# A change to a kernel

A Trainium2 kernel in raw Bass. Each change is traced through the code before it is run; then its result is given, and at the end why.

## The inputs

From the reference program:

~~~python
kernel_name = 'mk_xattn_ffn_d1_seqx_r2_6bf6b0'
~~~

The reference program's inputs, by name, type and shape:

~~~text
x: float32 [32, 512, 512]
ctx_1024: float32 [32, 512, 512]
L0_ffn_W_exp: float32 [512, 2048]
L0_ffn_b_exp: float32 [2048]
L0_ffn_up_weights: float32 [11, 1024, 2, 2]
L0_ffn_up_bias: float32 [2048]
L0_ffn_down_weights: float32 [11, 1024, 2, 2]
L0_ffn_W_con: float32 [2048, 512]
L0_ffn_b_con: float32 [512]
L0_ffn_down_bias: float32 [512]
~~~

## The kernel

This version passes the check below. Parts that the changes do not touch are left out, as marked.

~~~python
import concourse.bass as bass
from concourse import mybir
from contextlib import ExitStack
def xattn_ffn_program(nc, x_in, ctx_in, w_exp, b_exp, up_w, up_bias, down_w, w_con, b_con, down_bias, out):
    f32 = mybir.dt.float32
    f32r = mybir.dt.float32r
    i32 = mybir.dt.int32
    ALU = mybir.AluOpType
    ACT = mybir.ActivationFunctionType
    P = 128
    B, S, D = x_in.shape
    H = w_exp.shape[1]
    KD = D // P
    KH = H // P
# ... lines 15 to 17 left out
    E = P // KH
    R = P // E
# ... lines 20 to 31 left out
    NX = 16
# ... lines 33 to 53 left out
    with es:
        def sb(name, shape, dt=f32, stack=es):
            return stack.enter_context(nc.sbuf_tensor(name, shape, dt))
        def sem(name):
            return es.enter_context(nc.semaphore(name))
# ... lines 59 to 64 left out
        LX = sb("LX", [P, 2, KH, P], stack=fold)
# ... lines 66 to 107 left out
        ident = sb("ident", [P, P])
        scr = sb("scr", [P, 8 * P])
        carry = sb("carry", [P, D // Q])
        keep = sb("keep", [P, T + 1], i32)
        st1 = sb("st1", [P, J, 6])
        mv1 = sb("mv1", [P, J, 2])
        ve1 = sb("ve1", [P, J])
        rstd1 = sb("rstd1", [P, J])
        st2 = sb("st2", [P, J, 6])
        mv2 = sb("mv2", [P, J, 2])
        ve2 = sb("ve2", [P, J])
        rstd2 = sb("rstd2", [P, J])
        neg_half = sb("neg_half", [P, J])
        wait_pad = sb("wait_pad", [P, J + 1])
        eps = sb("eps", [P, J])
        gelu_bias = sb("gelu_bias", [P, KH])
        hc_up = scr[:, 0:HIGH * PAIRS * 4].rearrange("p (s m e) -> p s m e", s=HIGH, m=PAIRS)
        same_e = scr[:, 128:128 + E]
        bias_rows = scr[0:2 * KH, 256:256 + P]
        bcol = scr[:, 384:384 + 2 * KH]
        yb = scr[:, 448:448 + KH]
        ybt = scr[:, 512:512 + 4 * PAIRS].rearrange("p (e m) -> p e m", e=4)
        high_half = scr[:, 640:640 + R * KH // 2]
        high_full = scr[:, 768:768 + R * KH]
        bias_tmp = kvT[:, :, :].rearrange("p b i -> p (b i)")
        gelu_even = scr[:, 576:576 + KH]
        rank_matrix = scr[:, 768:768 + P]
        def rank_major(a):
            return a.rearrange("p (e r) -> p r e", e=E)
        def flat(a):
            return a.rearrange("p a b -> p (a b)")
        low_src = [flat(Z[:, 0:8, :]), flat(wcon[:, 8:16, :])]
        low_parts = [csrc_a[:, :], csrc_b[:, :]]
        low_rows = [a.rearrange("k (s n) -> k s n", s=2)
                    for a in (Z[0:KH, 8, 0:4 * P], flat(LX[:, 1, 0:4, :])[0:KH])]
        low_lanes = [flat(a)[0:KH, 0:6 * P].rearrange("k (n m) -> k n m", m=P)
                     for a in (Z[:, 14:16, :], wcon[:, 0:2, :])]
        top_src = [flat(Z[:, 10:12, :]), flat(WT[:, 8:10, :])]
        top_parts = [parts_up[:, :], csrc_a[:, 8 * P:16 * P]]
        top_choice = flat(HX[:, 0, 0:8, :]).rearrange("p (o b m) -> p o b m", o=4, b=2)
        part_choice = flat(HX[:, 0, 8:12, :]).rearrange("p (s b m) -> p s b m", s=2, b=2)
        high_src = [flat(HX[:, 1, 0:8, :]), flat(HX[:, 1, 8:16, :])]
# ... lines 150 to 161 stand in the diff
        ctx_loaded = [sem("ctxa_loaded"), sem("ctxb_loaded")]
        out_stored = sem("out_stored")
        last_stored = sem("last_stored")
        ident_zero = sem("ident_zero")
        ident_ready = sem("ident_ready")
        sel_zero = sem("sel_zero")
        sel_ready = sem("sel_ready")
        const_ready = sem("const_ready")
        const_base = sem("const_base")
        neg_ready = sem("neg_ready")
        mask_ready = sem("mask_ready")
        sel_rounded = sem("sel_rounded")
        parts_zeroed = [sem("parts_up_zeroed"), sem("parts_dn_zeroed")]
        coef_hi = sem("coef_hi")
        coef_lo = sem("coef_lo")
        coef_spread = sem("coef_spread")
        path_product = sem("path_product")
        low_matrix_ready = sem("low_matrix_ready")
        high_matrix_ready = sem("high_matrix_ready")
        bcol_turned = sem("bcol_turned")
        bcol_kept = sem("bcol_kept")
        bias_low = sem("bias_low")
        yb_kept = sem("yb_kept")
        yb_step = sem("yb_step")
        gelu_even_ready = sem("gelu_even_ready")
        rank_matrix_ready = sem("rank_matrix_ready")
        gelu_ranked = sem("gelu_ranked")
        gelu_bias_ready = sem("gelu_bias_ready")
        fold_made = sem("fold_made")
        fold_kept = {"act": sem("fold_kept_act"), "dve": sem("fold_kept_dve")}
        hi_split = sem("hi_split")
        neg_ident_ready = sem("neg_ident_ready")
        hi_taken = sem("hi_taken")
        bias_row_ready = sem("bias_row_ready")
        high_loaded = [sem("high_up_loaded"), sem("high_dn_loaded")]
        HIGH_LOADS = KH - 1
        wsum_ready = sem("wsum_ready")
        top_spread = sem("top_spread")
        top_zeroed = sem("top_zeroed")
        top_sel_ready = sem("top_sel_ready")
        sel_padded = sem("sel_padded")
        lanes_ready = sem("lanes_ready")
# ... lines 204 to 289 left out
        PLAIN = range(len(WHOLE), PARTED[0])
        def low_part(dn, stage, lane):
            rows, off, n = src_place(stage)
            return low_parts[dn][lane:lane + rows, off:off + n].rearrange("q (b x) -> q b x", b=2)
        def low_whole(dn, stage):
            rows, off, n = src_place(stage)
            return low_src[dn][0:rows, off:off + n].rearrange("q (x b) -> q b x", b=2)
        def parts_zero(dn):
            first, last = src_place(PARTED[0])[1], sum(src_place(PARTED[-1])[1:])
            return low_parts[dn][:, first:last].bitcast(f32)
        def spreads(dn, stage):
            return dn * (LOWS + HIGH) + stage + 1
        SPREAD_ORDER = (list(range(LOWS + HIGH)), [*range(PARTED[0]), *range(LOWS, LOWS + HIGH), *PARTED])
        def spread_count(dn, stage):
            return dn * (LOWS + HIGH) + SPREAD_ORDER[dn].index(stage) + 1
        UP_DONE = LOWS + HIGH
        ALL_DONE = 2 * UP_DONE
        def path_stage(eng, cur, prev, coef, stage):
            lanes, outer = coef.shape[0], coef.shape[1]
            return eng.tensor_tensor(out=cur.rearrange("p (o a l) -> p o a l", o=outer, a=2),
                                     in0=prev.rearrange("p (o l) -> p o l", o=outer).unsqueeze(2)
                                     .to_broadcast([lanes, outer, 2, 1 << stage]), in1=coef, op=ALU.mult)
        def top_part(dn, lane):
            return top_parts[dn][lane:lane + 4].rearrange("q (b x) -> q b x", b=2)
        def top_whole(dn):
            return top_src[dn][0:4].rearrange("q (x b) -> q b x", b=2)
        TOP_PLACE = ((4, 0, 1, 2), (0, 1, 2, 3))
        TOPS = len(TOP_PLACE[0])
        TOP_FREED = (None, PARTED[0] - 1, PARTED[0], LOWS - 1)
        def w1_columns(w, r):
            return w[:, :, :, r * E:(r + 1) * E].rearrange("p k c e -> p c k e")
        Zd = Z[:, :, :].rearrange("p a b -> p (a b)").rearrange("p (c h) -> p c h", c=KD)
        def kept(kind, i, bank):
            whole = bank[:, :]
            if kind == "WT":
                return WT[:, i, :], whole
            if kind == "low_up":
                return low_folded[:, i, :], whole
            if kind == "high_up":
                return w1_columns(W1f, i), whole.rearrange("p (c k e) -> p c k e", c=KD, e=E)
            if kind == "turn_high":
                return HX[:, 1, 4 * i:4 * i + 4, :].rearrange("p a b -> p (a b)"), whole
            if kind == "high_dn":
# ... lines 333 to 339 stand in the diff
            assert kind == "back"
            return wcon[:, i, :], whole
        def w2_slot(i):
            slot = W2_USE[i][0]
            if slot in W2_W1F:
                return w2s[:, W2_W1F[slot]:W2_W1F[slot] + 2, :]
            if slot in W2_DIRECT:
                par, kk = W2_DIRECT[slot]
                return w2r[:, par, kk, :, :]
            if slot == W2_APART:
                return w2s[:, 1:NP + 2:NP, :]
            return w2x[:, W2_NEXT_X[slot], :, :]
        def w2_space_free(eng, i):
            slot, use = W2_USE[i]
            if use:
                eng.wait_ge(w2_stored[slot], use * NX)
            elif slot in W2_W1F:
                eng.wait_ge(w1_lo, NG * (W2_W1F[slot] % NP + 1))
            elif slot == W2_APART:
                eng.wait_ge(w1_lo, NG)
            elif slot == 5:
                eng.wait_ge(w1_lo, NG * (NP - 1))
            elif slot == 12:
                eng.wait_ge(w1_lo, NG * NP)
        def wait_w2_stored(eng, k):
            slot, use = W2_USE[W2_ORDER.index(k)]
            eng.wait_ge(w2_stored[slot], (use + 1) * NX)
        def w1_stage(n, g):
            m0, m1 = GROUPS[g]
            if n % 2:
                return w1r[:, m0:m1, :, :]
            pos, first = ((6, 0), (6, 2), (4, 0))[g]
            return xop[:, pos, :, :, :].rearrange("p v c n -> p (v c n)").rearrange("p (m a n) -> p m a n", m=4, a=2)\
                [:, first:first + m1 - m0, :, :]
        def w1_store_of(n, g):
            return w1_stored[n % 2][g], n // 2
        def w1_group(n, g):
            p = W1_ORDER[n]
            if g == 0:
                return W1f[:, p, :, :].rearrange("p (m c) n -> p m (c n)", m=2)
            if g == 1:
                return W1f[:, p + NP, 2:4, :].rearrange("p (m c) n -> p m (c n)", m=1)
            return stmp[:, n % 2, :, :]
# ... lines 383 to 403 left out
        def load_high(eng, weights, dn):
            for b in range(HIGH):
                rows, off, n = src_place(b)
                top = KH >> (b + 1)
                src = weights[LOW + b].rearrange("(i l e n) x y -> i e l (n x y)", i=top, e=E, n=R)
                dst = high_src[dn][0:rows, off:off + n].rearrange("q (l n) -> q l n", l=1 << b)
                for i in range(top):
                    eng.dma_start(dst[i * E:(i + 1) * E], src[i]).then_inc(high_loaded[dn], NX)
# ... lines 412 to 423 left out
        def _(sp):
# ... lines 425 to 442 left out
            up_src = up_dram.rearrange("k (e r) d -> (k e) (r d)", e=E)
# ... lines 444 to 448 left out
            wcon_src = w_con.rearrange("(k e r) d -> (k e) (r d)", e=E, r=R)
# ... lines 450 to 556 left out
            end = U - 1
            for j in range(J):
                store_last_row(sp, j, (0, 1))
            sp.wait_ge(out_stored, end * (2 * G * NX) + J * G * NX)
            sp.wait_ge(last_stored, G * NX)
        @block.gpsimd
        def _(pool):
            nc.gpsimd.memset(ident[:, :], 0.0).then_inc(ident_zero, 1)
            pool.wait_ge(ident_zero, 1)
            nc.gpsimd.affine_select(out=ident[:, :], in_=ident[:, :], compare_op=ALU.not_equal, fill=1.0, base=0,
                                    pattern=[[-1, P]], channel_multiplier=1).then_inc(ident_ready, 1)
            pool.wait_ge(sel_zero, 1)
            def choose(a, stage):
                rows = (P // 2) >> stage
                for bit in range(2):
                    v = a[0:rows, bit, :].rearrange("q (a b) -> q a b", b=1 << stage)
                    nc.gpsimd.affine_select(out=v, in_=v, compare_op=ALU.not_equal, fill=1.0, base=bit,
                                            pattern=[[-1, P >> stage], [0, 1 << stage]], channel_multiplier=2)\
                        .then_inc(sel_ready, 1)
            def choose_high(b):
                top = KH >> (b + 1)
                for bit in range(2):
                    v = sel[0:E * top, b, bit, :].rearrange("q (i t l e) -> q i t l e", t=2, l=1 << b, e=E)[:, :, bit]
                    nc.gpsimd.affine_select(out=v, in_=v, compare_op=ALU.not_equal, fill=1.0, base=0,
                                            pattern=[[-E, top], [0, 1 << b], [-1, E]], channel_multiplier=1)\
                        .then_inc(sel_ready, 1)
            nc.gpsimd.memset(sel_parts[:, :, :, :].bitcast(f32), 0.0).then_inc(sel_padded, 1)
            nc.gpsimd.memset(top_sel[:, :, :, :].bitcast(f32), 0.0).then_inc(sel_padded, 1)
            pool.wait_ge(sel_zero, 2)
            for stage in reversed(PARTED):
                choose(part_choice[:, stage - PARTED[0]], stage)
            v = top_choice[0:Q].rearrange("q o b (h m) -> q o b h m", h=2)
            for bit in range(2):
                nc.gpsimd.affine_select(out=v[:, :, bit, bit, :], in_=v[:, :, bit, bit, :], compare_op=ALU.not_equal,
                                        fill=1.0, base=0, pattern=[[-1, 4], [0, P // 2]], channel_multiplier=1)\
                    .then_inc(top_sel_ready, 1)
            for stage in reversed(PLAIN):
                choose(sel[:, HIGH + stage - PLAIN[0]], stage)
            load_coefs(pool, down_w, 1)
            nc.gpsimd.memset(parts_zero(1), 0.0).then_inc(parts_zeroed[1], 1)
            load_high(pool, down_w, 1)
            for b in range(HIGH):
# ... lines 599 to 605 stand in the diff
            nc.gpsimd.memset(top_parts[1].bitcast(f32), 0.0).then_inc(top_zeroed, 1)
            def high_matrix(dn):
                pool.wait_ge(path_product, ALL_DONE if dn else UP_DONE)
                pool.wait_ge(mask_ready, 1)
                if dn:
                    pool.wait_ge(coef_spread, ALL_DONE)
                nc.gpsimd.tensor_tensor(
                    out=HX[:, dn, :, :].rearrange("p r (k e) -> p r k e", e=E),
                    in0=high_full.rearrange("p (r k) -> p r k", r=R).unsqueeze(3).to_broadcast([P, R, KH, E]),
                    in1=same_e.unsqueeze(1).unsqueeze(1).to_broadcast([P, R, KH, E]), op=ALU.mult)\
                    .then_inc(high_matrix_ready, 1)
            def rstd_rows(t):
                pool.wait_ge(mean1_ready, t * J + J)
                nc.gpsimd.tensor_tensor(out=ve1[:, :], in0=mv1[:, :, 1], in1=eps[:, :], op=ALU.add).then_inc(eps1_added, 1)
                pool.wait_ge(eps1_added, t + 1)
                nc.gpsimd.tensor_tensor(out=rstd1[:, :], in0=ve1[:, :], in1=neg_half[:, :], op=ALU.pow)\
                    .then_inc(rstd1_ready, 1)
            def rstd_gated(t, js=range(J)):
                for j in js:
                    pool.wait_ge(mean2_ready, t * J + (j + 1))
                    nc.gpsimd.tensor_tensor(out=ve2[:, j:j + 1], in0=mv2[:, j, 1:2], in1=eps[:, j:j + 1], op=ALU.add)\
                        .then_inc(eps2_added, 1)
                    pool.wait_ge(eps2_added, t * J + (j + 1))
                    nc.gpsimd.tensor_tensor(out=rstd2[:, j:j + 1], in0=ve2[:, j:j + 1], in1=neg_half[:, j:j + 1],
                                            op=ALU.pow).then_inc(rstd2_ready, 1)
            def add_bias(t, h, x, js=range(J)):
                for j in js:
                    pool.wait_ge(xn_ready, t * J + (j + 1))
                    nc.gpsimd.tensor_tensor(out=x[:, J * h + j, :], in0=x[:, J * h + j, :], in1=bias_row[:, :],
                                            op=ALU.add).then_inc(bias_added, 1)
            def weight_sums(n):
                p = W1_ORDER[n]
                a11, a12 = w1_group(n, 0)[:, 0, :], w1_group(n, 0)[:, 1, :]
                a21 = W1f[:, p + NP, 0:2, :].rearrange("p c n -> p (c n)")
                a22 = w1_group(n, 1)[:, 0, :]
                s2, s1, s3, s4 = (stmp[:, n % 2, i, :] for i in range(4))
                wait(pool, w1_lo, (n - 1) * NG)
                nc.gpsimd.tensor_tensor(out=s1, in0=a21, in1=a22, op=ALU.add).then_inc(wsum_ready, 1)
                pool.wait_ge(wsum_ready, 4 * n + 1)
                nc.gpsimd.tensor_tensor(out=s2, in0=s1, in1=a11, op=ALU.subtract).then_inc(wsum_ready, 1)
                nc.gpsimd.tensor_tensor(out=s3, in0=a11, in1=a21, op=ALU.subtract).then_inc(wsum_ready, 1)
                pool.wait_ge(wsum_ready, 4 * n + 3)
# ... lines 648 to 663 left out
            weight_sums(5)
            rstd_gated(1, (3,))
            weight_sums(6)
            weight_sums(7)
            pool.wait_ge(bias_row_ready, 1)
            add_bias(1, 1, xs[0], (0, 1))
            add_bias(1, 1, xs[0], (2, 3))
            pool.wait_ge(coef_loaded, NX)
            pool.wait_ge(yb_kept, 1)
            n = 0
            def step(ins):
                nonlocal n
                n += 1
                ins.then_inc(yb_step, 1)
            for bit in range(HIGH):
                v = yb.rearrange("p (h s l) -> p h s l", s=2, l=1 << bit)
                c = hc_up[:, bit, :, :].rearrange("p (h l) e -> p h l e", l=1 << bit)
                tt = ybt.rearrange("p e (h l) -> p e h l", l=1 << bit)
                if n:
                    pool.wait_ge(yb_step, n)
                for e in range(4):
                    step(nc.gpsimd.tensor_tensor(out=tt[:, e], in0=v[:, :, e % 2, :], in1=c[:, :, :, e], op=ALU.mult))
                pool.wait_ge(yb_step, n)
                for o in range(2):
                    step(nc.gpsimd.tensor_tensor(out=v[:, :, o, :], in0=tt[:, 2 * o], in1=tt[:, 2 * o + 1], op=ALU.add))
            pool.wait_ge(yb_step, n)
            nc.gpsimd.tensor_tensor(out=gelu_even, in0=yb, in1=bcol[:, KH:2 * KH], op=ALU.add)\
                .then_inc(gelu_even_ready, 1)
            pool.wait_ge(m_done, NM)
            add_bias(0, 0, xs[0])
            def body(u, x):
                for h in range(2):
                    rstd_rows(u * 2 + h)
                    rstd_gated(u * 2 + h)
                    add_bias(u * 2 + h, h, x)
            for u in range(1, U):
                body(u, xs[u % 2])
            end = U - 1
            pool.wait_ge(ya_out, U * J)
            for g in range(G):
                pool.dma_start(out_rows[g, end * 2], xs[end % 2][Q * g:Q * g + Q, 0:J, :]).then_inc(last_stored, NX)
        @block.scalar
# ... lines 706 to 713 stand in the diff
                if kind == "low_dn":
                    act.wait_ge(fold_made, n + 1)
                    w2_space_free(act, i)
                    act.activation(w2_slot(i)[:, 0, :], bank[:, :], ACT.Copy).then_inc(hi_split, 1)
                    if i % 2:
                        act.wait_ge(hi_taken, i // 2 + 1)
                        act.activation(w2_slot(i - 1)[:, 1, :], ps_f[(n - 1) % 3][:, :], ACT.Copy)\
                           .then_inc(fold_kept["act"], 1)
                elif FOLD[n][2] == "act":
                    act.wait_ge(fold_made, n + 1)
                    act.activation(*kept(kind, i, bank), ACT.Copy).then_inc(fold_kept["act"], 1)
            def square(u, h):
                act.wait_ge(ctx_loaded[h], (u + 1) * (G * NX))
                act.activation(ctx_rows_of(h), ctx_rows_of(h), ACT.Square).then_inc(squared, 1)
            def coefs_hi(dn, stage):
                act.wait_ge(low_loaded[dn], LOW_LOADS * NX)
                act.wait_ge(parts_zeroed[dn], 1)
# ... lines 731 to 737 stand in the diff
                for g in groups:
                    if g == 2:
                        act.wait_ge(wsum_ready, 4 * n + 4)
                    stored, count = w1_store_of(n, g)
                    wait(act, stored, count * NX)
                    act.activation(w1_stage(n, g)[:, :, 0, :], w1_group(n, g), ACT.Copy).then_inc(w1_hi, 1)
            def tokens_hi(u, m, first):
                if not first:
                    act.wait_ge(m_done, u * PER + (m + 1 - NM))
                if m in (0, 1):
                    if first:
                        wait_kept(act, "tokens", J - 1)
                    else:
                        act.wait_ge(xT_moved[0], moved_by(u))
                elif m == 5:
                    if first:
                        wait_kept(act, "tokens", 2 * J - 1)
                    else:
                        act.wait_ge(xT_moved[1], moved_by(u))
                else:
                    act.wait_ge(xsum_ready, u * 4 + {3: 1, 4: 2, 2: 3, 6: 4}[m])
                act.activation(xop[:, XPOS[m], 0, :, :], x_source(m), ACT.Copy).then_inc(xhi_ready, 1)
            def top_hi(dn):
                act.wait_ge(top_loaded[dn], NX)
                act.wait_ge(top_zeroed, dn + 1)
                act.activation(top_part(dn, 0), top_whole(dn), ACT.Copy).then_inc(coef_hi, 1)
            act.wait_ge(ident_ready, 1)
            act.activation(scr[:, 1016:1024], ident[:, 0:8], ACT.Gelu)
            for k in range(KH):
                if k == KH // 2:
                    for stage in PARTED:
                        coefs_hi(0, stage)
                    top_hi(0)
                    act.dma_start(bias_row[:, :], b_con.partition_broadcast(P)).then_inc(bias_loaded, NX)
                    act.dma_start(bias_tmp, down_bias.partition_broadcast(P)).then_inc(bias_loaded, NX)
                    for stage in PARTED:
                        coefs_hi(1, stage)
                fold_step("WT", k)
            for k in range(KH):
# ... lines 777 to 782 stand in the diff
            act.wait_ge(path_product, UP_DONE)
            act.wait_ge(mask_ready, 1)
            for e in range(E):
                last = act.activation(HX[:, 0, :, :].rearrange("p r (k e) -> p r k e", e=E)[:, :, :, e],
                                      high_full.rearrange("p (r k) -> p r k", r=R), ACT.Copy, scale=same_e[:, e:e + 1])
            last.then_inc(high_matrix_ready, 1)
            for r in range(R):
                fold_step("high_up", r)
                if r == 6:
# ... lines 792 to 806 stand in the diff
            weights_hi(1)
            for r in range(3, 8):
                fold_step("high_dn", r)
            weights_hi(2)
            for r in range(8, 12):
                fold_step("high_dn", r)
            weights_hi(3)
            fold_step("high_dn", 12)
            for i in range(2):
                fold_step("tokens", i)
            for r in range(13, R):
                fold_step("high_dn", r)
            for i in range(2, J):
                fold_step("tokens", i)
            weights_hi(4)
            for q in range(KH // 4):
                fold_step("turn_low", q)
            for k in range(4):
                fold_step("back", k)
            weights_hi(5)
            for k in range(4, 10):
                fold_step("back", k)
            for i in range(J, J + 2):
                fold_step("tokens", i)
            weights_hi(6)
            for k in range(10, KH):
                fold_step("back", k)
            for i in range(J + 2, 2 * J):
                fold_step("tokens", i)
            tokens_hi(0, 0, True)
            for k in range(2):
                fold_step("low_dn", k)
            tokens_hi(0, 1, True)
            for k in range(2, 4):
                fold_step("low_dn", k)
            weights_hi(7)
            for k in range(4, 6):
                fold_step("low_dn", k)
            tokens_hi(0, 3, True)
            for k in range(6, 8):
                fold_step("low_dn", k)
            tokens_hi(0, 5, True)
            for k in range(8, W2_BEHIND):
# ... lines 850 to 852 left out
            def body(u, par, first, last):
                def copy(p, i, bank, m):
                    act.wait_ge(m_done, u * PER + (p * NM + m + 1))
                    act.activation(st[:, i, :], bank[:, :], ACT.Copy).then_inc(copied, 1)
# ... lines 857 to 866 left out
                def round_g(p, q, n):
# ... lines 868 to 870 left out
                    act.activation(ghi[:, p % 2, q, :], g32[:, q, :], ACT.Copy).then_inc(ghi_ready, 1)
                for p in range(NP):
# ... lines 873 to 887 left out
                    if first and p == 0:
# ... lines 889 to 897 left out
                        act.activation(gelu_bias[:, :], ps_yb[:, 0:KH], ACT.Copy).then_inc(gelu_bias_ready, 1)
# ... lines 899 to 938 left out
        def _(dve):
# ... lines 940 to 950 left out
            nc.vector.reduce_sum(same_e, ident[:, :].rearrange("p (k e) -> p e k", e=E), axis=mybir.AxisListType.X)\
# ... lines 952 to 959 left out
            def path_products(dn, first, stages, places, full, spare, outer):
                prev = None
                for stage in range(stages):
# ... lines 963 to 966 left out
                    if prev is None:
                        last = nc.vector.tensor_copy(cur.rearrange("p (o a l) -> p o a l", o=outer, a=2),
                                                     spread_view(ps[bank][:, col:col + n], first, stage, outer))
                    else:
                        dve.wait_ge(path_product, spreads(dn, first + stage - 1))
                        banks = max(1, n // 512)
                        m = n // banks
                        for c in range(banks):
                            coef = spread_view(ps[bank + c][:, col:col + m], first, stage, outer // banks)
                            last = path_stage(nc.vector, cur[:, c * m:(c + 1) * m],
                                              prev[:, c * m // 2:(c + 1) * m // 2], coef, stage)
                    last.then_inc(path_product, 1)
# ... lines 979 to 998 left out
            def low_products(dn):
                if dn:
                    dve.wait_ge(low_matrix_ready, 1)
                path_products(dn, 0, LOWS, LOW_PLACE, half[:, :], flat(LX[:, dn, :, :]), KH)
            def top_products(dn):
                dve.wait_ge(path_product, spreads(dn, LOWS - 1))
                for c, bank in enumerate(TOP_PLACE[dn]):
                    dve.wait_ge(top_spread, dn * TOPS + c + 1)
                    whole, paths = LX[:, dn, 4 * c:4 * c + 4, :], half[:, 2 * c * P:2 * (c + 1) * P]
                    coef = spread_view(ps[bank][:, :], 0, LOW - 1, KH // 4)
                    if dn:
                        last = nc.vector.tensor_tensor(
                            out=whole.rearrange("p o (r a e) -> p o a e r", r=R, a=2),
                            in0=paths.rearrange("p (o e r) -> p o e r", o=KH // 4, r=R).unsqueeze(2)
                            .to_broadcast([P, KH // 4, 2, E // 2, R]),
                            in1=coef.rearrange("p o a (e r) -> p o a e r", r=R), op=ALU.mult)
                    else:
                        last = path_stage(nc.vector, flat(whole), paths, coef, LOW - 1)
# ... lines 1017 to 1362 left out
                nc.vector.tensor_tensor(out=x_end[:, J + j, :], in0=end_bank[j][:, :], in1=x_end[:, J + j, :], op=ALU.add)\
                    .then_inc(yb_out, 1)
            low_part_end(2)
            add_b(end, NP - 2, x_end, J - 1)
            low_part_end(3)
            for j in range(J):
                finish_end(j)
            for j in range(J):
                add_b_end(j)
        @block.tensor
        def _(pe):
            pe.wait_ge(ident_ready, 1)
            def spread(dn):
                def stage_spread(src, place, stage, choice, order):
                    rows, off, n = src_place(stage)
                    bank, col = place
                    v = src[0:rows, off:off + n].rearrange(order, o=KH, a=2, b=2)
                    for bit in range(2):
                        last = nc.tensor.matmul(ps[bank][:, col:col + n // 2], sel[0:rows, choice, bit, :],
                                                v[:, :, :, :, bit], start=(bit == 0), stop=(bit == 1))
                    last.then_inc(coef_spread, 1)
                def whole_spread(place, stage):
                    bank, col = place
                    n = 2 << stage
                    for i in range(n):
                        at = col + i * KH
                        last = nc.tensor.matmul(ps[bank][:, at:at + KH], low_lanes[dn][:, n - 2 + i, :], ident[0:KH, 0:KH],
                                                start=True, stop=True)
                    last.then_inc(coef_spread, 1)
                def parted_spread(place, stage):
                    rows, off, n = src_place(stage)
                    bank = place[0]
                    for c in range(n // 1024):
                        for bit in range(2):
                            at = off + bit * (n // 2) + c * 512
                            last = nc.tensor.matmul(ps[bank + c][:, :], sel_parts[:, stage - PARTED[0], bit, :],
                                                    low_parts[dn][:, at:at + 512],
                                                    start=(bit == 0), stop=(bit == 1))
                    last.then_inc(coef_spread, 1)
                def top(cs):
                    pe.wait_ge(top_sel_ready, 4)
                    pe.wait_ge(coef_lo, dn * PARTS + PARTS)
                    for c in cs:
                        if dn:
                            pe.wait_ge(path_product, spreads(dn, LOWS - 1))
                        elif TOP_FREED[c] is not None:
                            pe.wait_ge(path_product, spreads(dn, TOP_FREED[c]))
                        for bit in range(2):
                            last = nc.tensor.matmul(ps[TOP_PLACE[dn][c]][:, :], top_sel[:, c, bit, :],
                                                    top_parts[dn][:, bit * 512:(bit + 1) * 512],
                                                    start=(bit == 0), stop=(bit == 1))
                        last.then_inc(top_spread, 1)
                def low(stages):
                    pe.wait_ge(low_loaded[dn], LOW_LOADS * NX)
                    for stage in stages:
                        if dn:
                            pe.wait_ge(path_product, max(stage, 3) + 1)
                        if stage in WHOLE:
                            pe.wait_ge(lanes_ready, 3 * dn + 2 * stage + 1)
                            whole_spread(LOW_PLACE[stage], stage)
                        elif stage in PARTED:
# ... lines 1424 to 1429 stand in the diff
                            stage_spread(low_src[dn], LOW_PLACE[stage], stage, HIGH + stage - PLAIN[0], "q (o l a b) -> q o a l b")
                def high(stages):
                    pe.wait_ge(high_loaded[dn], HIGH_LOADS * NX)
                    pe.wait_ge(sel_ready, 2 * (len(PARTED) + len(PLAIN) + HIGH))
                    if dn:
                        pe.wait_ge(path_product, UP_DONE)
                    for b in stages:
                        stage_spread(high_src[dn], HIGH_PLACE[b], b, b, "q (l o a b) -> q o a l b")
                return low, high, top
            def fold_step(kind, i):
                n = fold_at(kind, i)
                bank = ps_f[n % 3]
                if n >= 3:
                    who, count = kept_count[n - 3]
                    pe.wait_ge(fold_kept[who], count)
                if kind == "low_up":
                    nc.tensor.matmul(bank[:, :], LX[:, 0, i, :], WT[:, i, :], start=True, stop=True)\
                        .then_inc(fold_made, 1)
                    return
                if kind == "low_dn":
                    k = W2_ORDER[i]
                    wait_kept(pe, "back", k)
                    nc.tensor.matmul(bank[:, :], LX[:, 1, k, :], wcon[:, k, :], start=True, stop=True)\
                        .then_inc(fold_made, 1)
                    if i % 2:
                        pe.wait_ge(neg_ident_ready, 1)
                        pe.wait_ge(hi_split, i)
                        nc.tensor.matmul(ps_f[(n - 1) % 3][:, :], neg_ident[:, :], w2_slot(i - 1)[:, 0, :],
                                         start=False, stop=True, skip_group_check=True).then_inc(hi_taken, 1)
                    return
                if kind == "tokens":
                    pe.wait_ge(xn_ready, i + 1)
                for c in range(4):
                    o = bank[:, c * P:(c + 1) * P]
                    block_c = slice(c * P, (c + 1) * P)
                    if kind == "WT":
                        last = nc.tensor.transpose(o, wexp[:, c, i * P:(i + 1) * P], ident[:, :])
                    elif kind == "high_up":
                        last = nc.tensor.matmul(o, Z[:, i, block_c], HX[:, 0, i, :], start=True, stop=True)
                    elif kind == "turn_high":
                        last = nc.tensor.transpose(o, HX[:, 1, 4 * i + c, :], ident[:, :])
# ... lines 1471 to 1477 stand in the diff
                        last = nc.tensor.transpose(o, Zd[:, c, i * P:(i + 1) * P], ident[:, :])
                last.then_inc(fold_made, 1)
            spread_low, spread_high, spread_top = spread(0)
            spread_low_dn, spread_high_dn, spread_top_dn = spread(1)
            for k in range(KH):
                if k == KH // 2:
                    spread_low(range(LOWS))
                if k % 4 == 0:
                    pe.wait_ge(wexp_loaded[k // 4], NX)
                if k == 3 * KH // 4:
                    spread_top((0, 1))
                if k == 3 * KH // 4 + 2:
                    spread_top((2,))
                fold_step("WT", k)
            spread_top((3,))
            pe.wait_ge(low_matrix_ready, 1)
# ... lines 1494 to 1499 stand in the diff
            pe.wait_ge(high_matrix_ready, 1)
            for r in range(R):
                if r % 4 == 0:
                    pe.wait_ge(z_loaded[r // 4], NX)
                fold_step("high_up", r)
                if r == 3:
# ... lines 1506 to 1523 stand in the diff
                wait_kept(pe, "turn_high", r // 4)
                fold_step("high_dn", r)
                if r == R - 4:
                    for i in range(2):
                        fold_step("tokens", i)
            for i in range(2, J):
                fold_step("tokens", i)
# ... lines 1531 to 1537 stand in the diff
                if k == 10:
                    for i in range(J, J + 2):
                        fold_step("tokens", i)
                fold_step("back", k)
            for i in range(J + 2, 2 * J):
                fold_step("tokens", i)
            wait_kept(pe, "turn_low", KH // 4 - 1)
            def product(u, p, m, first):
                n = p * NM + m
                slot = n % RING
                if p == 0:
                    pe.wait_ge(xlo_ready, u * NM + (XPOS[m] + 1))
                if first and n < NM:
                    pe.wait_ge(w1_lo, NG * (NP - 1) + [m0 <= m < m1 for m0, m1 in GROUPS].index(True) + 1)
                else:
                    pe.wait_ge(w1_loaded[slot], u * (PER // RING * NX) + (n // RING + (slot == RING - 1)) * NX)
                if m == 0 and not (first and p == 0):
                    pe.wait_ge(gelu_ready, u * (NP * 4) + (p * 4 - 1))
                if m == 2:
                    pe.wait_ge(copied, u * (NP * 3) + (p * 3 + 1))
                if m == 3 and not (first and p == 0):
                    pe.wait_ge(h_ready, u * (NP * 3) + p * 3)
                if m == 4:
                    pe.wait_ge(copied, u * (NP * 3) + (p * 3 + 2))
                if m == 5:
                    pe.wait_ge(copied, u * (NP * 3) + (p * 3 + 3))
                if m == 6:
                    pe.wait_ge(h_ready, u * (NP * 3) + (p * 3 + 2))
                bank = (ps_b, ps_a, ps_b, ps_c, ps_b, ps_c, ps_b)[m]
                opens = m in (0, 1, 3)
                terms = [(w, v, c) for c in range(2) for w, v in ((0, 0), (0, 1), (1, 0))]
                for i, (w, v, c) in enumerate(terms):
                    last = nc.tensor.matmul(bank[:, :], w1r[:, slot, w, c * P:(c + 1) * P], xop[:, XPOS[m], v, c, :],
                                            start=(opens and i == 0), stop=(i == len(terms) - 1), skip_group_check=True)
                last.then_inc(m_done, 1)
            terms_of = ((ghi, 0), (ghi, 1), (glo, 0))
            def down_a(u, p, part, first):
                kk, js = part // 2, (0, 1) if part % 2 == 0 else (2, 3)
                q = (0, 3)[kk]
                if first and p == 0 and part == 0:
                    wait_kept(pe, "low_dn", KH - 2)
                    wait_kept(pe, "low_dn", KH - 1)
                if part == 0:
# ... lines 1581 to 1685 left out
~~~

## The check

Each version is built for the chip and then run in the instruction-level simulator with its race detector on. The run must end, and the outputs must be finite and agree with the reference within bounds. A version can fail by a data race, a semaphore race, a deadlock, NaN or inf, wrong values, a read of memory that it has not written, or a refusal by the build. The simulator fills memory that was never written with NaN and refuses most reads of bytes that still belong to an earlier tile.

## Change 1, to the kernel above

~~~diff
--- before.py
+++ after.py
@@ -150,12 +150,14 @@
         ps = [es.enter_context(nc.psum_tensor(f"ps{i}", [P, 512], f32)) for i in range(8)]
         ps_a, ps_b, ps_c, ps_yb = ps[0:4]
         ps_ya = ps[4:8]
+        bias_turned = ps[3][:, 0:2 * KH]
         end_bank = (ps_yb, ps_a, ps_c, ps_b)
         ps_f = ps[5:8]
         low_loaded = [sem("low_up_loaded"), sem("low_dn_loaded")]
         top_loaded = [sem("top_up_loaded"), sem("top_dn_loaded")]
         coef_loaded = sem("coef_loaded")
         bias_loaded = sem("bias_loaded")
+        bias_rows_loaded = sem("bias_rows_loaded")
         wexp_loaded = [sem(f"wexp_loaded{c}") for c in range(4)]
         wcon_loaded = [sem("wcon_low_loaded"), sem("wcon_high_loaded")]
         x_loaded = [sem("xa_loaded"), sem("xb_loaded")]
@@ -333,7 +335,8 @@
                 return Zd[:, :, :].rearrange("p c (k r e) -> p c k r e", k=KH, r=R)[:, :, :, i, :],\
                     whole.rearrange("p (c k e) -> p c k e", c=KD, e=E)
             if kind == "turn_low":
-                return LX[:, 1, 4 * i:4 * i + 4, :].rearrange("p a b -> p (a b)"), whole
+                return LX[:, 1, 4 * i:4 * i + 4, :].rearrange("p a (r e) -> p a r e", e=E),\
+                    whole.rearrange("p (a e r) -> p a r e", a=4, e=E)
             if kind == "tokens":
                 return raw[:, i // J, :, :].rearrange("p c (g j i) -> p c g j i", g=G, j=J)[:, :, :, i % J, :],\
                     whole.rearrange("p (c g i) -> p c g i", c=KD, g=G)
@@ -599,7 +602,7 @@
                 choose_high(b)
             nc.gpsimd.memset(neg_half[:, :], -0.5).then_inc(neg_ready, 1)
             nc.gpsimd.memset(eps[:, :], EPS).then_inc(neg_ready, 1)
-            pool.wait_ge(bias_loaded, 4 * NX)
+            pool.wait_ge(bias_loaded, 2 * NX)
             nc.gpsimd.tensor_tensor(out=bias_row[:, :], in0=bias_row[:, :], in1=bias_tmp, op=ALU.add)\
                 .then_inc(bias_row_ready, 1)
             pool.wait_ge(fold_made, fold_at("low_up", KH - 1) + 1)
@@ -706,8 +709,8 @@
         def _(act):
             load_coefs(act, up_w, 0)
             load_top(act, up_w, 0)
-            act.dma_start(bias_rows[0:KH, :], b_exp.rearrange("(k p) -> k p", p=P)).then_inc(bias_loaded, NX)
-            act.dma_start(bias_rows[KH:2 * KH, :], up_bias.rearrange("(k p) -> k p", p=P)).then_inc(bias_loaded, NX)
+            act.dma_start(bias_rows[0:KH, :], b_exp.rearrange("(k p) -> k p", p=P)).then_inc(bias_rows_loaded, NX)
+            act.dma_start(bias_rows[KH:2 * KH, :], up_bias.rearrange("(k p) -> k p", p=P)).then_inc(bias_rows_loaded, NX)
             def fold_step(kind, i):
                 n = fold_at(kind, i)
                 bank = ps_f[n % 3]
@@ -731,7 +734,6 @@
                 act.activation(low_part(dn, stage, 0), low_whole(dn, stage), ACT.Copy).then_inc(coef_hi, 1)
             def weights_hi(n, groups=range(NG)):
                 if n == 0:
-                    act.wait_ge(bias_low, 1)
                     wait_kept(act, "high_up", R - 1)
                 if n == 1:
                     act.wait_ge(top_spread, 2 * TOPS)
@@ -777,6 +779,11 @@
                 fold_step("low_up", k)
                 if k == 1:
                     square(0, 0)
+                if k == 3:
+                    act.wait_ge(bcol_turned, 1)
+                    act.activation(bcol, bias_turned, ACT.Copy).then_inc(bcol_kept, 1)
+            act.wait_ge(bias_low, 1)
+            act.activation(yb, bias_turned[:, 0:KH], ACT.Copy).then_inc(yb_kept, 1)
             top_hi(1)
             act.dma_start(hc_up, up_w[LOW:LOW + HIGH].rearrange("s (m p) a b -> p s m (a b)", p=P))\
                .then_inc(coef_loaded, NX)
@@ -792,15 +799,11 @@
                     square(0, 1)
                     act.wait_ge(coef_spread, ALL_DONE)
                     act.activation(neg_ident[:, :], ident[:, :], ACT.Copy, scale=-1.0).then_inc(neg_ident_ready, 1)
-                if r == 13:
-                    act.wait_ge(bcol_turned, 1)
-                    act.activation(bcol, ps[4][:, 256:256 + 2 * KH], ACT.Copy).then_inc(bcol_kept, 1)
             for q in range(R // 4):
                 fold_step("turn_high", q)
             weights_hi(0)
             for r in range(3):
                 fold_step("high_dn", r)
-            act.activation(yb, ps[4][:, 256:256 + KH], ACT.Copy).then_inc(yb_kept, 1)
             act.wait_ge(high_matrix_ready, 2)
             act.activation(rank_matrix.rearrange("p (r e) -> p r e", e=E), rank_major(ident[:, :]), ACT.Copy)\
                .then_inc(rank_matrix_ready, 1)
@@ -1424,6 +1427,8 @@
                             i = stage - PARTED[0]
                             pe.wait_ge(sel_rounded, 2)
                             pe.wait_ge(coef_lo, dn * PARTS + i + 1)
+                            if dn:
+                                pe.wait_ge(yb_kept, 1)
                             parted_spread(LOW_PLACE[stage], stage)
                         else:
                             pe.wait_ge(sel_ready, 2 * (LOWS - stage))
@@ -1471,7 +1476,7 @@
                     elif kind == "high_dn":
                         last = nc.tensor.matmul(o, wcon[:, i, block_c], HX[:, 1, i, :], start=True, stop=True)
                     elif kind == "turn_low":
-                        last = nc.tensor.matmul(o, LX[:, 1, 4 * i + c, :], rank_major(ident[:, :]), start=True, stop=True)
+                        last = nc.tensor.transpose(o, LX[:, 1, 4 * i + c, :], ident[:, :])
                     elif kind == "tokens":
                         last = nc.tensor.transpose(o, kv[:, i % J, block_c], ident[:, :])
                     elif kind == "back":
@@ -1494,6 +1499,16 @@
             for k in range(KH):
                 wait_kept(pe, "WT", k)
                 fold_step("low_up", k)
+                if k == 0:
+                    pe.wait_ge(bias_rows_loaded, 2 * NX)
+                    nc.tensor.transpose(bias_turned, bias_rows, ident[0:2 * KH, 0:2 * KH]).then_inc(bcol_turned, 1)
+                if k >= KH // 2:
+                    if k == KH // 2:
+                        pe.wait_ge(bcol_kept, 1)
+                    for i in (2 * k - KH, 2 * k - KH + 1):
+                        last = nc.tensor.matmul(bias_turned[:, i:i + 1], LX[:, 0, i, :], bcol[:, i:i + 1],
+                                                start=True, stop=True)
+            last.then_inc(bias_low, 1)
             spread_high(range(HIGH))
             spread_low_dn(range(PARTED[0]))
             spread_high_dn(range(HIGH))
@@ -1506,18 +1521,9 @@
                     spread_low_dn(PARTED)
                 if r == 9:
                     spread_top_dn((0, 1, 2, 3))
-                if r == 11:
-                    pe.wait_ge(path_product, ALL_DONE)
-                    pe.wait_ge(bias_loaded, 4 * NX)
-                    nc.tensor.transpose(ps[4][:, 256:256 + 2 * KH], bias_rows, ident[0:2 * KH, 0:2 * KH])\
-                        .then_inc(bcol_turned, 1)
             pe.wait_ge(high_matrix_ready, 2)
             for q in range(R // 4):
                 fold_step("turn_high", q)
-            pe.wait_ge(bcol_kept, 1)
-            for k in range(KH):
-                last = nc.tensor.matmul(ps[4][:, 256 + k:257 + k], LX[:, 0, k, :], bcol[:, k:k + 1], start=True, stop=True)
-            last.then_inc(bias_low, 1)
             for r in range(R):
                 if r % (R // 2) == 0:
                     pe.wait_ge(wcon_loaded[r // (R // 2)], NX)
@@ -1531,7 +1537,6 @@
             pe.wait_ge(low_matrix_ready, 2)
             for q in range(KH // 4):
                 fold_step("turn_low", q)
-            pe.wait_ge(yb_kept, 1)
             wait_kept(pe, "high_dn", R - 2)
             wait_kept(pe, "high_dn", R - 1)
             for k in range(KH):
~~~

### Trace

1. Hunks in diff order.
   - Names: `bias_turned = ps[3][:, 0:2 * KH]` and semaphore `bias_rows_loaded`.
   - `kept("turn_low")`: destination and source become four-dimensional, with an (e r) to (r e) reorder.
   - Pool: `bias_loaded` threshold goes from 4*NX to 2*NX.
   - ACT: both `bias_rows` DMAs now increment `bias_rows_loaded`.
   - `weights_hi(0)`: the `bias_low` wait is removed.
   - ACT `low_up` loop: the `bcol` copy moves to k == 3, and the `yb` copy follows the loop after a `bias_low` wait. Both old copies from `ps[4]` are removed.
   - PE `low`: a `yb_kept` wait is added for PARTED stages when `dn`.
   - PE `turn_low`: plain transpose instead of a matmul with permuted identity.
   - PE `low_up` loop: bias transpose at k == 0, two bias matmuls per trip from k == KH // 2, `bias_low` after the loop.
   - PE: removed are the r == 11 block (waits on `path_product` ALL_DONE and `bias_loaded`), the old bias loop with its `bcol_kept` wait, and the late `yb_kept` wait.

2. Sizes. `E = P // KH` and `R = P // E`, so R = KH. `low_lanes` holds 6 matrices indexed `n - 2 + i`, which gives stages 0 and 1 as WHOLE. The four `range(4)` wexp loads with `k // 4` give KH = 16, so E = 8, R = 16. Stage s then spreads to 16 * 2^(s+1) columns: 32, 64, 128, 256, 512, 1024. Stage 4 fills one bank and stage 5 two.

3. Who owns bank 3? `LOW_PLACE` and `HIGH_PLACE` are left out, but printed lines constrain them. `TOP_PLACE[0]` is (4, 0, 1, 2) with `TOP_FREED = (None, PARTED[0] - 1, PARTED[0], LOWS - 1)`: bank 0 is freed by stage 3, bank 1 by stage 4, bank 2 by stage 5. Stage 5 needs two consecutive banks from `ps[bank + c]`, and since bank 1 is released by stage 4 alone, stage 5 occupies 2 and 3. `ps_f` takes 5 to 7 while these spreads run. The high stages (32+64+128+256 = 480 columns) cannot share bank 0, which has 480 low columns. If they were in bank 3, the stage 5 down spread, which waits only `path_product` >= 6, would overwrite high-down data. They therefore fit bank 4. So bank 3 has two earlier or later kinds of user: stage 5 and `TOP_PLACE[1]` entry 3.

4. Is the up stage 5 product finished with bank 3 before the new transpose? PE passes `pe.wait_ge(low_matrix_ready, 1)` before the loop. The LX up matrix is made by `top_products`, whose first line is `dve.wait_ge(path_product, spreads(dn, LOWS - 1))`, and stage 5's last product carries that increment. The increment line of `low_matrix_ready` is left out, but the old `low_up` matmuls read LX[:, 0] behind the same wait. Bank 3 is then idle.

5. First trip, k = 0. PE runs `fold_step("low_up", 0)`, waits `bias_rows_loaded` for 2*NX = 32, and transposes `bias_rows` [32, 128] into [128, 32]. Both DMAs increment this semaphore by 16; the total of 32 is only reached with both complete, and no other printed line increments it. The Trainium skill says only the full count means landed, and a sum over all issued DMAs satisfies that. Output is fp32 like its input, and the identity is 32 by 32. It is legal and 32 columns fit the bank.

6. k = 3 on ACT: `act.wait_ge(bcol_turned, 1)`, then the copy to `bcol` = scr 384:416, increment `bcol_kept`. Meanwhile PE runs k = 1 to 7 into `ps_f` only, so no TensorE write shares bank 3 with this read. At k = 8 PE waits `bcol_kept` 1. Does this cycle? ACT needs fold_made through low_up 3 at most, made before k = 8, plus `square`'s DMA wait. PE's transpose needs only DMA. No cycle.

7. Bias matmuls: k = 8 gives i = 0, 1; k = 12 gives 8, 9; k = 15 gives 14, 15. All 16 columns are covered once. Each is a one-column group with start and stop, reading LX[:, 0, i] and `bcol[:, i:i+1]`. Starting a group clears bits for the whole bank and quadrants, but nothing here accumulates, so earlier columns keep their data, as the Trainium skill's PSUM page states. The old loop had the same operands. Overwriting the transposed columns follows the `bcol_kept` wait.

8. `last.then_inc(bias_low, 1)` is attached to the i = 15 matmul. TensorE matmuls complete in program order per the skill's TensorE page, so the count covers all columns. ACT waits it and copies `bias_turned[:, 0:KH]` to `yb`. Does ACT blocking there hold back anything PE needs to reach k = 15? PE at k = 15 needs the keeper of low_up 12. ACT has already issued all its `low_up` copies. A DVE keeper would have to sit behind `top_hi(1)` for a cycle; before the change `top_hi(1)` also came after ACT's last `low_up` copy. The DVE interleave is left out; nothing printed makes a cycle.

9. Next TensorE writes after `bias_low`: `spread_high` (bank 4), `spread_low_dn(range(PARTED[0]))` (bank 0), `spread_high_dn` (bank 4). Then at r == 3 `spread_low_dn(PARTED)` reaches bank 3 and meets `if dn: pe.wait_ge(yb_kept, 1)`. ACT issues the `yb` copy before any `high_up` step, so the increment arrives. `spread_top_dn` to bank 3 comes later and waits the stage 5 down product. The read of `yb` is thus ordered before every reuse.

10. Removed waits. `bias_low` in `weights_hi(0)`: ACT has already passed `act.wait_ge(bias_low, 1)` earlier in its stream, so any reuse of LX space is still ordered. ALL_DONE at r == 11: it protected `ps[4]` columns 256 on; `turn_high` is still behind `high_matrix_ready` 2, whose pool side waits ALL_DONE. The late `yb_kept` is implied by the r == 3 one on the same engine.

11. `bias_loaded`: the printed increments left are `bias_row` and `bias_tmp`, 32 in total, and pool waits 32, just what it reads. The PE reader of the old count is gone. Any further waiter would be in left-out lines.

12. Earlier writes in scr: `bcol` 384:416 and `yb` 448:464 against `same_e` 128:136, `bias_rows` 256:384, `ybt` 512:544, `gelu_even` 576:592, `high_half` 640:768, `high_full` 768:1024, `hc_up` 0:128. No overlap. Pool reads `yb` and `bcol` after `yb_kept`; the `yb` copy itself depended through `bias_low` on `bcol_kept`, so both are written.

13. `turn_low`. Old: bank column r*8+e held LX transposed column e*16+r, stored unchanged. New: the bank holds column e*16+r in plain order; destination (r e) takes source `p (a e r) -> p a r e`. Destination r*8+e receives e*16+r, identical. Both shapes are [128, 4, 16, 8], partition plus three free dimensions, the same rank as the existing `tokens` copy. fp32 transposes into fp32. The in-place write to LX[:, 1] still follows `fold_made`, after all four transposes of that group.

14. Forecast: no fault found. The riskiest new access is ACT's `yb` read of bank 3 against the stage 5 down spread, closed by the added `pe.wait_ge(yb_kept, 1)`. The remaining doubt lies in the left-out placement tables and DVE ordering. The version should pass.

Verdict before the run: it passes the check (chance of passing: 88 in 100).

### Result

The version passed the check. It also gave the right result on a Trainium2 chip.

## Why change 1 passed

A near version failed with a data race:

~~~text
PsumBankConflict: PSUM bank conflict (core 0): Activation READ(ps0) and the earlier PE WRITE(ps0) both use PSUM bank 0, partitions 0-31, and nothing orders them: the earlier instruction is PE instruction #131 and engine Activation is only synchronized with PE instructions through #121.
Prior Instruction I-16714 :  PE Matmult out=[dt.float32@ps0_set+464:[[512, 128], [1, 16]]] in=[dt.float32@ident_set:[[128, 16], [1, 16]], dt.float32@wcon_set+128:[[8192, 16], [1, 128]]] start_tensor_calc=True stop_tensor_calc=True tile_size=(32, 128) tile_position=(0, 0)  update:S[coef_spread]++1
[cut]
~~~

From that version to this one:

~~~diff
--- before.py
+++ after.py
@@ -151,5 +151,5 @@
         ps_a, ps_b, ps_c, ps_yb = ps[0:4]
         ps_ya = ps[4:8]
-        bias_turned = ps[0][:, 512 - 2 * KH:512]
+        bias_turned = ps[3][:, 0:2 * KH]
         end_bank = (ps_yb, ps_a, ps_c, ps_b)
         ps_f = ps[5:8]
@@ -1409,5 +1409,4 @@
                         if dn:
                             pe.wait_ge(path_product, spreads(dn, LOWS - 1))
-                            pe.wait_ge(yb_kept, 1)
                         elif TOP_FREED[c] is not None:
                             pe.wait_ge(path_product, spreads(dn, TOP_FREED[c]))
@@ -1429,4 +1428,6 @@
                             pe.wait_ge(sel_rounded, 2)
                             pe.wait_ge(coef_lo, dn * PARTS + i + 1)
+                            if dn:
+                                pe.wait_ge(yb_kept, 1)
                             parted_spread(LOW_PLACE[stage], stage)
                         else:
~~~

The dangerous access is ACT's late read `act.activation(yb, bias_turned[:, 0:KH], ACT.Copy)`. After `bias_low`, PE runs on into the next spreads unless something stops it. Here `bias_turned` is in `ps[3]`, which the down spreads first reach with the two-bank `PARTED` stage. The added `if dn: pe.wait_ge(yb_kept, 1)` stands before that `parted_spread`. The `spread_top_dn` writes come later on the same engine.

The near version placed `bias_turned` in `ps[0][:, 512 - 2 * KH:512]`, columns 480 to 511, and waited for `yb_kept` only in `top`. Its message shows PE writing `ps0` columns 464 to 479 from `wcon`: `whole_spread` of down stage 0, second lane matrix. That write comes from `spread_low_dn(range(PARTED[0]))`, issued before any `yb_kept` wait. The columns are disjoint, but the rule, stated in the Trainium skill's PSUM page and in the message, goes by bank and partitions. The Activation read is likely the `yb` copy: the eight `spread_high` matmuls plus two of stage 0 span #121 to #131, if #121 is the `bias_low` matmul.

The earlier `bcol` read is covered by `pe.wait_ge(bcol_kept, 1)`.

The trace in hindsight. The forecast was right. Step 9 decided it: it follows bank 3 from `bias_low` to its next TensorE write and finds `yb_kept` in front. Step 3 is false in one count: it gives bank 3 two kinds of user, but `ps_yb` is also `ps[3]` and is read later for `gelu_bias`. That use comes after the `yb` copy, so the forecast stands. Steps 3 and 9 rested on the left-out `LOW_PLACE` and `HIGH_PLACE`. The near message confirms one piece, down stage 0 in bank 0 at columns 448 to 479. Bank 4 for the high stages stays an inference that the pass agrees with. Step 8 left the DVE interleave open; the completed run settles that no deadlock arises there. Step 4 leaned on the left-out increment of `low_matrix_ready`, and step 11 on no left-out waiter needing the old `bias_loaded` count. The chip run gave the right result too.

To carry over. When a PSUM scratch region moves to another bank, list every later access by another engine than the reader to any column of that bank, here TensorE's writes, and check that the reader's semaphore, or a wait that implies it, is waited on before the first of them on each engine, not only before a later one.
